# A change to a kernel

A Trainium2 kernel in raw Bass. Each change is traced through the code before it is run; then its result is given, and at the end why.

## The inputs

From the reference program:

~~~python
kernel_name = 'mk_gnn_resnorm_d4_gnn_r64_be6ec7'
~~~

The reference program's inputs, by name, type and shape:

~~~text
x: float32 [50000, 128]
src: int32 [12500]
dst: int32 [12500]
edge_attr_128: float32 [12500, 128]
edge_type_8: int32 [12500]
L0_gnn_W1: float32 [384, 128]
L0_gnn_b1: float32 [128]
L0_gnn_W2: float32 [128, 128]
L0_gnn_b2: float32 [128]
L0_gnn_U1: float32 [256, 128]
L0_gnn_ub1: float32 [128]
L0_gnn_U2: float32 [128, 128]
L0_gnn_ub2: float32 [128]
L0_gnn_gamma: float32 [128]
L0_gnn_beta: float32 [128]
L1_gnn_W: float32 [128, 256]
L1_gnn_b: float32 [128]
L2_gnn_W_rel: float32 [8, 128, 128]
L2_gnn_W_self_w: float32 [128, 128]
L2_gnn_W_self_b: float32 [128]
L3_gnn_W1: float32 [256, 128]
L3_gnn_b1: float32 [128]
L3_gnn_W2: float32 [128, 1]
L3_gnn_b2: float32 [1]
L3_gnn_Wl: float32 [128, 128]
L3_gnn_bl: float32 [128]
~~~

## The kernel

This version passes the check below. Parts that the changes do not touch are left out, as marked.

~~~python
import concourse.bass as bass
from concourse import mybir
from contextlib import ExitStack
F32, BF16, I32, U32 = mybir.dt.float32, mybir.dt.bfloat16, mybir.dt.int32, mybir.dt.uint32
ALU = mybir.AluOpType
ACT = mybir.ActivationFunctionType
N, E, D, R = 50000, 12500, 128, 8
P, T = 125, 4
B = P * T
G = E // B
AW = 132
SINK = B
EPS = 1e-5
TABLES = "natural_log_exp_and_others"
Q = N // G // B
# ... lines 16 to 24 left out
class Banks:
    def __init__(self, m, products, read):
        self.m, self.K, self.read = m, products, read
        self.of = [k % 3 for k in range(products)]
# ... lines 29 to 32 left out
    def free(self, eng, g, k):
        before = max(n for n in range(k - self.K, k) if self.of[n % self.K] == self.of[k])
        if not (isinstance(g, int) and self.K * g + before < 0):
            eng.wait_ge(self.read, self.K * g + before + 1)
def index(ap):
    return bass.IndirectOffsetOnAxis(ap=ap, axis=0)
# ... lines 39 to 42 left out
def allocate(nc, m, ctx, prefix):
    m.spent, m.fresh = m.spent + m.fresh, []
    def sb(name, shape, dt=F32):
        return ctx.enter_context(nc.sbuf_tensor(f"{prefix}_{name}", shape, dt))
# ... lines 47 to 49 left out
    def pool_sem(name):
        return m.ctx.enter_context(nc.semaphore(f"{prefix}_{name}"))
# ... lines 52 to 70 left out
        sb, sem, pool_sem = allocate(nc, m, ctx, "setup")
# ... lines 72 to 147 left out
            pe.wait_ge(raw_in, 48)
            pe.wait_ge(made, 10)
            for i in range(3):
                nc.tensor.transpose(m.pm[0][:, i * D:(i + 1) * D], raw[:, i, :], m.ident[:, :]).then_inc(turned, 1)
class Dedupe:
    def __init__(self, nc, m, sb, sem, lead, width):
# ... lines 154 to 160 stand in the diff
        self.split_part, self.split_done = sem("split_part"), sem("split_done")
        if lead:
            self.early = sb("early", [P, T, P], BF16)
            self.off = sb("off", [P, T])
            self.lidx = [sb(f"lidx{i}", [P, T], U32) for i in range(2)]
            self.early_done, self.cnt_mm = sem("early_done"), sem("cnt_mm")
            self.off_done, self.lidx_done = sem("off_done"), sem("lidx_done")
    def dve_same(self, dve, g, par, ids):
        nc, m = self.nc, self.m
        if self.lead:
            dve.wait_ge(self.lidx_done, g)
# ... lines 172 to 196 stand in the diff
        nc, m = self.nc, self.m
        dve.wait_ge(self.lidx_done, g)
        nc.vector.tensor_tensor(self.off[:, :], m.sink[:, :], self.key[:, :], ALU.subtract).then_inc(self.off_done, 1)
        dve.wait_ge(self.cnt_mm, g + 1)
        dve.wait_ge(self.off_done, 3 * g + 1)
        nc.vector.scalar_tensor_tensor(self.off[:, :], m.pz[0:P, 0:T], 0.5, self.off[:, :], ALU.is_gt,
                                       ALU.mult).then_inc(self.off_done, 1)
        dve.wait_ge(self.off_done, 3 * g + 2)
        nc.vector.tensor_tensor(self.off[:, :], self.off[:, :], self.key[:, :], ALU.add).then_inc(self.off_done, 1)
        dve.wait_ge(self.off_done, 3 * g + 3)
        dve.wait_ge(stored, nth(16, g, par) - 16)
        if not (isinstance(g, int) and g < 2):
# ... lines 209 to 211 left out
    def upper(x):
        return x.bitcast(BF16).rearrange("p t (n h) -> p t n h", h=2)[:, :, :, 1]
    def pool_split(self, pool, g, msg):
        nc = self.nc
        pool.wait_ge(self.sum_mm, g)
        nc.gpsimd.tensor_tensor(self.rest[0][:, :, :], msg, self.upper(msg), ALU.subtract).then_inc(self.split_part, 1)
# ... lines 218 to 224 stand in the diff
        pe.wait_ge(self.sum_copied, 2 * g)
        parts = [self.upper(x) for x in (msg, self.rest[0][:, :, :], self.rest[1][:, :, :])]
        for i in range(T):
# ... lines 228 to 234 stand in the diff
        act.wait_ge(self.sum_mm, g + 1)
        for i in range(2):
            self.nc.scalar.copy(dst[:, 2 * i:2 * i + 2, 0:self.width],
                                self.m.pa[i][0:P, 0:2 * AW].rearrange("p (c n) -> p c n", c=2)[:, :, 0:self.width]
                                ).then_inc(self.sum_copied, 1)
def act_softplus(nc, act, exp_done, n, z, buf, bias):
# ... lines 241 to 247 left out
def edges_mlp(nc, m, a):
    with ExitStack() as ctx:
        sb, sem, pool_sem = allocate(nc, m, ctx, "p0")
# ... lines 251 to 254 left out
        xT = [sb(f"xT{i}", [128, B]) for i in range(7)]
        hid = sb("hid", [128, B])
        dhid = [[sb(f"dhid{i}{q}", [128, B]) for q in range(Q)] for i in range(2)]
        msg = sb("msg", [P, T, AW])
# ... lines 259 to 268 left out
        t_done, t_copied = sem("t_done"), sem("t_copied")
        mm_done, mm_read = sem("mm_done"), sem("mm_read")
        exp_done, ln_done, low_done, prepared = sem("exp_done"), sem("ln_done"), sem("low_done"), sem("prepared")
        sp_began, pool_began = sem("sp_began"), sem("pool_began")
        dd = Dedupe(nc, m, sb, sem, lead=True, width=AW)
        J, K = 7, 10
# ... lines 275 to 283 left out
        def _(sp):
# ... lines 285 to 287 left out
            def load(g, par):
                until(src_in[par], nth(64, g, par) - 64)
                until(dst_in[par], nth(64, g, par) - 64)
                if not (isinstance(g, int) and g < 2):
                    until(dd.same_done, g - 1)
                    until(t_done, J * (g - 1))
# ... lines 294 to 297 left out
                sp.dma_start(dd.krow[par][:, :], a["src"][bass.ds(B * g, B)].partition_broadcast(P)
# ... lines 299 to 303 left out
            def store(g, par, more=True):
# ... lines 305 to 316 left out
                until(dd.lidx_done, g + 1)
                sp.dma_start(m.lead[0][bass.ds(g, 1), :, :].rearrange("g p n -> (g p) n"),
                             dd.lidx[par][:, :].bitcast(I32)).then_inc(lead_stored[par], 16)
# ... lines 320 to 338 left out
        def _(pool):
            clear_spent(pool, m)
            def gather(g, par):
                pool.wait_ge(ids_in[par], nth(48, g, par))
                pool.wait_ge(x_stored[par], nth(16, g, par) - 16)
                if not (isinstance(g, int) and g < 2):
                    pool.wait_ge(t_done, J * (g - 1))
                settled(pool, pool_began)
                for s, got in ((0, src_in), (1, dst_in)):
                    for j in range(T):
                        k = T * s + j
                        pool.indirect_dma_start(out=gx[par][:, k, :], out_offset=None, in_=a["x"][:, :],
                                                in_offset=index(ids[par][:, k:k + 1].bitcast(U32))
                                                ).then_inc(got[par], 16)
            def scatter(g, par):
                pool.wait_ge(dd.lidx_done, g + 1)
                pool.wait_ge(dd.sum_copied, 2 * (g + 1))
                pool.wait_ge(summed, 64 * g)
                settled(pool, pool_began)
                for j in range(T):
                    pool.indirect_dma_start(out=m.table[0][:, :], out_offset=index(dd.lidx[par][:, j:j + 1]),
                                            in_=out[par][:, j, :], in_offset=None, compute_op=ALU.add
                                            ).then_inc(summed, 16)
            def split(g):
                pool.wait_ge(mm_read, K * g + 4 + 1)
                dd.pool_split(pool, g, msg[:, :, :])
            def turn(g, par, more=True):
                split(g)
                if more:
                    gather(g + 2, par)
                scatter(g, par)
# ... lines 370 to 372 left out
            turn(0, 0)
            with pool.Fori(1, G - 2, 2) as g:
                turn(g, 1)
                turn(g + 1, 0)
            turn(G - 2, 1, False)
            turn(G - 1, 0, False)
            pool.wait_ge(summed, 64 * G)
        @block.tensor
        def _(pe):
            def turn(g, par, k, tiles):
                pe.wait_ge(t_copied, J * g + k + 1)
                bank = m.pt[(par * J + k) % 2]
                for j in range(T):
                    last = nc.tensor.transpose(bank[:, j * P:(j + 1) * P], tiles(j), m.ident[0:P, 0:P])
                last.then_inc(t_done, 1)
            def node_hidden(g, k):
                q = NODE[k]
                pe.wait_ge(t_copied, J * g + 3 + q + 3)
                banks.free(pe, g, k)
                nc.tensor.matmul(banks.bank(k)[:, 0:B], m.u1[:, 0, :], xT[3 + q][:, :], start=True,
                                 stop=True).then_inc(mm_done, 1)
            def node_output(g, par, q):
# ... lines 395 to 397 left out
                nc.tensor.matmul(banks.bank(6 + q)[:, 0:B], m.u2[:, :], dhid[par][q][:, :], start=True,
                                 stop=True).then_inc(mm_done, 1)
            def first_turns(g, par):
                pe.wait_ge(src_in[par], nth(64, g, par))
                turn(g, par, 0, lambda j: gx[par][:, j, :])
                pe.wait_ge(dst_in[par], nth(64, g, par))
                turn(g, par, 1, lambda j: gx[par][:, T + j, :])
                pe.wait_ge(ea_in[par], nth(16, g, par))
                turn(g, par, 2, lambda j: ea[par][:, j, :])
                pe.wait_ge(dx_in[par], nth(32, g, par))
                turn(g, par, 3, lambda j: dx[par][:, j, :])
            def step(g, par):
                pe.wait_ge(t_copied, J * g + 2 + 3)
                banks.free(pe, g, 0)
                for c in range(3):
                    last = nc.tensor.matmul(banks.bank(0)[:, 0:B], m.w1[:, c, :], xT[c][:, :], start=(c == 0),
                                            stop=(c == 2))
                last.then_inc(mm_done, 1)
                turn(g, par, 4, lambda j: dx[par][:, T + j, :])
                node_hidden(g, 1)
                turn(g, par, 5, lambda j: dx[par][:, 2 * T + j, :])
# ... lines 419 to 425 stand in the diff
                nc.tensor.matmul(banks.bank(4)[0:P, :], m.ones3[:, 0:P], m.b2row[:, :], start=True, stop=False)
                for j in range(T):
                    last = nc.tensor.matmul(banks.bank(4)[0:P, j * D:(j + 1) * D], hid[:, j * P:(j + 1) * P], m.w2[:, :],
                                            start=False, stop=(j == T - 1))
                last.then_inc(mm_done, 1)
                node_hidden(g, 5)
                if not (isinstance(g, int) and g == G - 1):
# ... lines 433 to 444 stand in the diff
            act.sem_inc(t_copied, 2)
            def copy(g, par, k):
                act.wait_ge(t_done, J * g + k + 1)
                if not (isinstance(g, int) and g == 0):
                    used = 0 if k < 3 else [n for n in NODE if NODE[n] == k - 3][0]
                    act.wait_ge(mm_done, K * (g - 1) + used + 1)
                nc.scalar.copy(xT[k][:, :], m.pt[(par * J + k) % 2][:, 0:B]).then_inc(t_copied, 1)
            def softplus(g, k, buf, bias):
                act.wait_ge(mm_done, K * g + k + 1)
                act_softplus(nc, act, exp_done, 5 * g + HID[k] + 1, banks.bank(k)[:, 0:B], buf, bias
                             ).then_inc(ln_done, 1)
            def sums(g, par):
                if not (isinstance(g, int) and g < 2):
                    act.wait_ge(summed, 64 * (g - 1))
                dd.act_sum(act, g, out[par])
            def step(g, par):
                if not (isinstance(g, int) and g == 0):
                    act.wait_ge(mm_done, K * (g - 1) + 4 + 1)
                softplus(g, 0, hid[:, :], m.b_b1)
                act.wait_ge(h_stored[par], nth(64, g, par) - 64)
                copy(g, par, 4)
                softplus(g, 1, dhid[par][0][:, :], m.b_ub1)
                copy(g, par, 5)
                softplus(g, 2, dhid[par][1][:, :], m.b_ub1)
                copy(g, par, 6)
                if not (isinstance(g, int) and g == 0):
# ... lines 471 to 473 left out
                if not (isinstance(g, int) and g == G - 1):
                    for k in range(4):
                        copy(g + 1, 1 - par, k)
            for k in range(4):
                copy(0, 0, k)
# ... lines 479 to 481 left out
        def _(dve):
            nc.vector.memset(msg[:, :, D:AW], 0.0).then_inc(prepared, 1)
            dve.wait_ge(prepared, 1)
            nc.vector.memset(msg[:, :, D:D + 1], 1.0).then_inc(prepared, 1)
            def finish(g, k, buf, bias):
                dve.wait_ge(ln_done, 5 * g + HID[k] + 1)
                dve_softplus(nc, dve, low_done, 5 * g + HID[k] + 1, banks.bank(k)[:, 0:B], buf, bias
                             ).then_inc(mm_read, 1)
            def step(g, par):
# ... lines 491 to 494 left out
                dve.wait_ge(mm_done, K * g + 5)
                dve.wait_ge(dd.sum_mm, g)
                nc.vector.tensor_copy(msg[:, :, 0:D], banks.bank(4)[0:P, :].rearrange("p (t n) -> p t n", t=T)
                                      ).then_inc(mm_read, 1)
                dve.wait_ge(ids_in[par], nth(48, g, par))
                dd.dve_same(dve, g, par, ids[par][:, 0:T])
                finish(g, 5, dhid[par][3][:, :], m.b_ub1)
                for q in range(Q):
                    if q == 3:
                        dd.dve_lead(dve, g, par, lead_stored[par], summed)
                    dve.wait_ge(mm_done, K * g + 7 + q)
                    nc.vector.bn_stats(m.stats[:, bass.ds(Q * g + q, 1), :].rearrange("p a b -> p (a b)"),
                                       banks.bank(6 + q)[:, 0:B]).then_inc(mm_read, 1)
            each_step(dve, step)
def nodes_mlp(nc, m, a):
    with ExitStack() as ctx:
        sb, sem, pool_sem = allocate(nc, m, ctx, "p1")
# ... lines 512 to 515 left out
        xT = [sb(f"xT{i}", [128, B]) for i in range(4)]
        h1 = [[sb(f"h1{i}{e}", [128, B]) for e in range(2)] for i in range(2)]
        h0 = sb("h0", [128, B])
# ... lines 519 to 526 left out
        t_done, t_copied = sem("t_done"), sem("t_copied")
        mm_done, mm_read = sem("mm_done"), sem("mm_read")
# ... lines 529 to 532 left out
        J, K = 4, 5
# ... lines 534 to 538 left out
        def _(sp):
# ... lines 540 to 542 left out
            def load(g, par):
                if not (isinstance(g, int) and g < 2):
                    until(ga_in[par], nth(128, g, par) - 128)
                    until(t_done, J * (g - 1))
# ... lines 547 to 578 left out
        def _(pool):
            clear_spent(pool, m)
            def step(g, par):
                pool.wait_ge(ids_in[par], nth(32, g, par))
                if not (isinstance(g, int) and g < 2):
                    pool.wait_ge(t_done, J * (g - 1))
                    pool.wait_ge(deg_done, g - 1)
                settled(pool, pool_began)
                for k in range(2 * T):
                    pool.indirect_dma_start(out=ga[par][:, k, :], out_offset=None, in_=m.table[0][:, :],
                                            in_offset=index(ids[par][:, k:k + 1].bitcast(U32))).then_inc(ga_in[par], 16)
# ... lines 590 to 605 left out
        def _(pe):
            def turn(g, k, tiles):
                pe.wait_ge(t_copied, J * g + k + 1)
                for j in range(T):
                    last = nc.tensor.transpose(m.pt[k % 2][:, j * P:(j + 1) * P], tiles(j), m.ident[0:P, 0:P])
                last.then_inc(t_done, 1)
            def hidden(g, k, x, sums=None):
                banks.free(pe, g, k)
                last = nc.tensor.matmul(banks.bank(k)[:, 0:B], m.u1[:, 0, :], xT[x][:, :], start=True, stop=sums is None)
                if sums is not None:
                    last = nc.tensor.matmul(banks.bank(k)[:, 0:B], m.u1[:, 1, :], xT[sums][:, :], start=False, stop=True)
                last.then_inc(mm_done, 1)
            def output(g, k, hid):
# ... lines 619 to 623 left out
                last.then_inc(mm_done, 1)
# ... lines 625 to 633 left out
            def step(g, par):
                pe.wait_ge(xs_in[par], nth(16, g, par))
                turn(g, 0, lambda j: xs[par][:, j, :])
                pe.wait_ge(ga_in[par], nth(128, g, par))
                turn(g, 1, lambda j: ga[par][:, j, 0:D])
                pe.wait_ge(t_copied, J * g + 0 + 3)
                hidden(g, 0, 0)
                turn(g, 2, lambda j: xs[par][:, T + j, :])
                pe.wait_ge(t_copied, J * g + 1 + 3)
                hidden(g, 1, 0, 1)
                turn(g, 3, lambda j: ga[par][:, T + j, 0:D])
                pe.wait_ge(t_copied, J * g + 3 + 3)
                hidden(g, 2, 2, 3)
                if not (isinstance(g, int) and g == 0):
# ... lines 648 to 653 left out
        def _(act):
            nc.scalar.preload_act_table_set(TABLES)
            act.sem_inc(t_copied, 2)
            def copy(g, k):
                act.wait_ge(t_done, J * g + k + 1)
                act.wait_ge(mm_done, K * g)
                nc.scalar.copy(xT[k][:, :], m.pt[k % 2][:, 0:B]).then_inc(t_copied, 1)
            def softplus(g, k, buf):
                act.wait_ge(mm_done, K * g + k + 1)
                act_softplus(nc, act, exp_done, 3 * g + k + 1, banks.bank(k)[:, 0:B], buf, m.b_ub1).then_inc(ln_done, 1)
            def step(g, par):
                copy(g, 0)
                copy(g, 1)
                softplus(g, 0, h0[:, :])
                act.wait_ge(h_stored[par], nth(32, g, par) - 32)
                copy(g, 2)
                softplus(g, 1, h1[par][0][:, :])
                copy(g, 3)
# ... lines 672 to 674 left out
        def _(dve):
            def finish(g, k, buf):
                dve.wait_ge(ln_done, 3 * g + k + 1)
                dve_softplus(nc, dve, low_done, 3 * g + k + 1, banks.bank(k)[:, 0:B], buf, m.b_ub1).then_inc(mm_read, 1)
# ... lines 679 to 682 left out
            def step(g, par):
# ... lines 684 to 688 left out
                if not (isinstance(g, int) and g == 0):
# ... lines 690 to 695 left out
                dve.wait_ge(mm_done, K * g + 4)
                nc.vector.tensor_copy(base[:, :, :], u0).then_inc(mm_read, 1)
                dve.wait_ge(mm_done, K * g + 5)
# ... lines 699 to 705 left out
        sb, sem, pool_sem = allocate(nc, m, ctx, "bn")
# ... lines 707 to 763 left out
def layers(nc, m, a, phase, out):
    plan = dense_plan(phase)
    S = len(plan)
    with ExitStack() as ctx:
        sb, sem, pool_sem = allocate(nc, m, ctx, f"l{phase}")
        ends = [("end", e) for e in range(2)]
        nodes = [("node", s, l) for s in range(S) for l in (3, 2, 1, 0)]
        if S == 2:
            units = [ends[0]] + nodes[0:4] + [ends[1]] + nodes[4:8]
        elif S == 1:
            units = ends + nodes
        else:
            units = ends
        U = len(units)
        def turns_of(u):
# ... lines 779 to 802 stand in the diff
                    if late:
                        order += late.pop(0)
        if late:
            order += late.pop(0)
# ... lines 807 to 815 stand in the diff
        ids = [sb(f"ids{i}", [P, 2 * T], I32) for i in range(2)]
        xs = [sb(f"xs{i}", [P, 2 * T, D]) for i in range(2)]
        xo = [sb(f"xo{i}", [P, 2 * T, D]) for i in range(2)]
        if phase > 1:
            ga = [sb(f"ga{i}", [P, 2 * T, AW]) for i in range(2)]
            factor = sb("factor", [P, 2, 2 * T])
        if phase in (2, 4):
            deg = [sb(f"deg{i}", [P, 2 * T]) for i in range(2)]
        if phase == 1:
            hs = [[sb(f"hs{i}{e}", [128, B]) for e in range(2)] for i in range(2)]
# ... lines 826 to 829 left out
        if phase == 3:
            hid = sb("hid", [128, B])
# ... lines 832 to 834 left out
        xT = {t: sb(f"xT{i}", [128, B]) for i, t in enumerate(jobs)}
        if phase < 4:
            if phase > 1:
                msg = sb("msg", [P, T, AW])
            sums = [sb(f"sums{i}", [P, T, AW]) for i in range(2)]
        rows = [sb(f"rows{i}", [P, 2 * T], I32) for i in range(2)]
        st, mv = sb("st", [P, U, T, 6]), sb("mv", [P, U, T, 2])
        logv, rstd, bias = (sb(x, [P, U, T]) for x in ("logv", "rstd", "bias"))
# ... lines 843 to 848 left out
        nx_in = [sem(f"nx_in{i}") for i in range(2)] if S else None
        n_stored = [sem(f"n_stored{i}") for i in range(2)] if S else None
# ... lines 851 to 853 left out
        t_done, t_copied = sem("t_done"), sem("t_copied")
        mm_done, mm_read = sem("mm_done"), sem("mm_read")
# ... lines 856 to 862 left out
        dd = Dedupe(nc, m, sb, sem, lead=(phase == 2), width=width) if phase < 4 else None
# ... lines 864 to 882 left out
        def message(par):
            return xo[par][:, T:2 * T, :] if phase == 1 else msg[:, :, :]
        def count(seq, item, g):
            return len(seq) * g + seq.index(item) + 1
        def read(item, g):
            return K * g + prods.index(item) + 1 if item in prods else J * g + jobs.index(item) + 3
        def bank_of(item):
            return banks.bank(prods.index(item))
        def nodes_wait(eng, g, par, u):
            p = slot_par(u[1], par)
            if S == 2:
# ... lines 894 to 898 left out
        def _(sp):
# ... lines 900 to 906 left out
            def load(g, par):
                if not (isinstance(g, int) and g < 2):
                    until(mm_read, read(("end", 1), g - 2))
                    if phase < 4:
                        until(dd.same_done, g - 1)
# ... lines 912 to 915 left out
                if phase < 4:
                    keys = a["dst" if phase == 2 else "src"]
                    sp.dma_start(dd.krow[par][:, :], keys[bass.ds(B * g, B)].partition_broadcast(P)
# ... lines 919 to 928 left out
            def load_rows(g, par):
                if phase == 2:
                    return
                if not (isinstance(g, int) and g < 2):
                    until(summed, (128 if phase == 4 else 64) * (g - 1))
                for e in range(2 if phase == 4 else 1):
                    sp.dma_start(rows[par][:, T * e:T * (e + 1)], whole(m.lead[e], g)).then_inc(rows_in[par], 16)
# ... lines 936 to 939 left out
            def store_nodes(g, s, par):
                if phase == 1:
                    at = (g - 2, 1) if s == 0 else (g - 1, 0)
                elif isinstance(g, int) and g < 3:
                    at = {2: ((G - 2, 1), (G - 1, 0), (G - 1, 1)), 3: tuple((G - 3 + i, 2) for i in range(3))}[phase][g]
                else:
                    at = (g - 3, phase)
                until(x_done, count(normed, ("node", s, 3), g))
                if phase > 1 or not (isinstance(g, int) and (g < 1 or (g < 2 and s == 0))):
                    p = slot_par(s, par)
                    sp.dma_start(whole(oq[at[1]], at[0]), flat(m.xb[4][1 - p][:, :, :])).then_inc(n_stored[p], 16)
                else:
                    sp.sem_inc(n_stored[slot_par(s, par)], 16)
            def step(g, par, nodes_next, load_next):
# ... lines 954 to 959 left out
                if S == 2:
# ... lines 961 to 964 left out
                until(x_done, count(normed, ("end", 1), g))
                if phase < 4:
                    sp.dma_start(whole(m.state[phase], g), flat(xo[par][:, :, :])).then_inc(x_stored[par], 16)
                if S:
                    store_nodes(g, S - 1, par)
                    next_nodes(S - 1)
                if phase == 2:
                    until(dd.lidx_done, g + 1)
                    sp.dma_start(whole(m.lead[1], g), dd.lidx[par][:, :].bitcast(I32)).then_inc(lead_stored[par], 16)
                if not (isinstance(g, int) and (g == 0 or g == G - 1)):
                    load_rows(g + 1, 1 - par)
            ahead = 2 if S == 1 else 1
# ... lines 977 to 980 left out
            for g in range(ahead if S else 0):
                for s in range(S):
                    load_nodes(g, s, g % 2)
            def one(g, par):
                nodes_next = ahead if S and g + ahead < G else None
# ... lines 986 to 988 left out
            with sp.Fori(4, G - 3, 2) as g:
                step(g, 0, ahead if S else None, True)
                step(g + 1, 1, ahead if S else None, True)
# ... lines 992 to 998 left out
            for p in range(2 if S else 0):
                sp.wait_ge(n_stored[p], 16 * sum(slot_par(s, g % 2) == p for g in range(G) for s in range(S)))
# ... lines 1001 to 1003 left out
        def _(pool):
            clear_spent(pool, m)
            def gather(g, par, e):
                pool.wait_ge(ids_in[par], nth(IDS, g, par))
                if not (isinstance(g, int) and g < 2):
                    pool.wait_ge(mm_read, read(("end", 1), g - 2))
                settled(pool, pool_began)
                for k in range(T * e, T * e + T):
                    pool.indirect_dma_start(out=ga[par][:, k, :], out_offset=None, in_=m.table[phase - 1][:, :],
                                            in_offset=index(ids[par][:, k:k + 1].bitcast(U32))).then_inc(ga_in[par], 16)
            def scatter(g, par):
                pool.wait_ge(dd.sum_copied, 2 * (g + 1))
                if phase == 2:
                    pool.wait_ge(dd.lidx_done, g + 1)
# ... lines 1018 to 1021 left out
                for j in range(T):
                    at = dd.lidx[par][:, j:j + 1] if phase == 2 else rows[par][:, j:j + 1].bitcast(U32)
                    pool.indirect_dma_start(out=m.table[phase][:, :], out_offset=index(at), in_=sums[par][:, j, :],
                                            in_offset=None, compute_op=ALU.add).then_inc(summed, 16)
            def finals(g, par, e):
                pool.wait_ge(x_done, count(normed, ("end", e), g))
# ... lines 1028 to 1030 left out
                for k in range(T * e, T * e + T):
                    pool.indirect_dma_start(out=out[:, :], out_offset=index(rows[par][:, k:k + 1].bitcast(U32)),
                                            in_=xo[par][:, k, :], in_offset=None, bounds_check=N - 1,
                                            oob_is_err=False).then_inc(summed, 16)
            def split(g, par):
                if phase == 1:
                    pool.wait_ge(x_done, count(normed, ("end", 1), g))
                    dd.pool_split(pool, g, xo[par][:, T:2 * T, :])
                else:
                    pool.wait_ge(msg_done, g + 1)
                    dd.pool_split(pool, g, msg[:, :, :])
            def turn(g, par, more=True):
                if phase == 4:
                    for e in range(2):
                        finals(g - 1, 1 - par, e)
                        if more:
                            gather(g + 2, par, e)
                    return
                split(g - 1, 1 - par)
                scatter(g - 1, 1 - par)
                if phase > 1 and more:
                    gather(g + 2, par, 0)
                    gather(g + 2, par, 1)
# ... lines 1054 to 1057 left out
            turn(1, 1)
            turn(2, 0)
            with pool.Fori(3, G - 2, 2) as g:
                turn(g, 1)
                turn(g + 1, 0)
            turn(G - 2, 1, False)
            turn(G - 1, 0, False)
# ... lines 1065 to 1073 left out
        def _(pe):
            def turn(g, par, job):
                kind, u = job
                if kind == "msg":
                    pe.wait_ge(x_done, count(normed, ("end", u), g))
                    tiles = xo[par][:, T * u:T * (u + 1), :]
                elif kind == "sum":
                    pe.wait_ge(pre_done, g + 1)
                    tiles = ga[par][:, T * u[1]:T * (u[1] + 1), 0:D]
                elif kind == "emb":
                    pe.wait_ge(pre_done, g + 1)
                    tiles = emb[:, T * u[1]:T * (u[1] + 1), :]
                else:
                    if u[0] == "end":
                        pe.wait_ge(xs_in[par], nth(XS, g, par))
                    elif u[1] == 0:
                        if not (isinstance(g, int) and g == 0):
                            pe.wait_ge(x_done, count(normed, ("node", S - 1, u[2] - 1), g - 1))
                    else:
                        pe.wait_ge(x_done, count(normed, ("node", 0, u[2] - 1), g))
                    tiles = x_of(u, par)[0]
                pe.wait_ge(t_copied, J * g + jobs.index(job) + 1)
                bank = m.pt[(par * J + jobs.index(job)) % 2]
                for j in range(T):
                    last = nc.tensor.transpose(bank[:, j * P:(j + 1) * P], tiles[:, j, :], m.ident[0:P, 0:P])
                last.then_inc(t_done, 1)
            def product(g, item):
                banks.free(pe, g, prods.index(item))
                return bank_of(item)
            def y(g, par, u):
                l = layer_of(u)
                if l == 0:
                    if u[0] == "end":
                        pe.wait_ge(xs_in[par], nth(XS, g, par))
                        lhs = hs[par][u[1]]
                    else:
                        nodes_wait(pe, g, par, u)
                        lhs = m.hb[slot_par(u[1], par)]
                    pairs = [(lhs, m.u2s[:, :])]
                else:
                    w = {1: m.l1w[:, 0, :], 2: m.l2w[:, :], 3: m.wl[:, :]}[l]
                    pairs = [(xT[t], m.l1w[:, 1, :] if t[0] == "sum" else w) for t in turns_of(u)]
                    pe.wait_ge(t_copied, read(turns_of(u)[-1], g))
# ... lines 1117 to 1119 left out
                for i, (lhs, w) in enumerate(pairs):
                    for j in range(T):
                        last = nc.tensor.matmul(bank[0:P, j * D:(j + 1) * D], lhs[:, j * P:(j + 1) * P], w,
                                                start=False, stop=(i == len(pairs) - 1 and j == T - 1))
                last.then_inc(mm_done, 1)
            def step(g, par):
# ... lines 1126 to 1137 stand in the diff
                        bank = product(g, ("rel", j, h))
                        nc.tensor.matmul(bank[0:P, :], xT[("msg", 0)][:, j * P:(j + 1) * P],
                                         m.wrel[:, 4 * h:4 * h + 4, :].rearrange("p r n -> p (r n)"),
                                         start=True, stop=True).then_inc(mm_done, 1)
                    elif kind == "z":
                        pe.wait_ge(t_copied, read(("msg", 1), g))
                        bank = product(g, ("z",))
                        for e in range(2):
                            last = nc.tensor.matmul(bank[:, 0:B], m.v1[:, e, :], xT[("msg", e)][:, :], start=(e == 0),
                                                    stop=(e == 1))
                        last.then_inc(mm_done, 1)
                    elif kind == "logit":
                        pe.wait_ge(mm_read, read(("z",), g))
                        pe.wait_ge(gate_arg, g)
                        for j in range(T):
# ... lines 1153 to 1165 stand in the diff
                act.wait_ge(bias_done, U * g + n + 1)
                for j in range(T):
                    last = nc.scalar.activation(o[:, j, :], o[:, j, :], ACT.Identity, bias=bias[:, n, j:j + 1],
                                                scale=rstd[:, n, j:j + 1])
                last.then_inc(x_done, 1)
# ... lines 1171 to 1182 stand in the diff
                        nc.scalar.activation(logv[:, n, :], mv[:, n, :, 1], ACT.Ln, bias=m.eps[0:P, :]).then_inc(log_done, 1)
                        act.wait_ge(log_done, U * g + n + 1)
                        nc.scalar.activation(rstd[:, n, :], logv[:, n, :], ACT.Exp, scale=-0.5).then_inc(rstd_done, 1)
                    elif kind == "norm":
                        norm(g, par, arg[0])
                    elif kind == "last" and not (isinstance(g, int) and g == 0):
                        norm(g - 1, 1 - par, units[-1])
                    elif kind == "logit":
                        act.wait_ge(gate_arg, g + 1)
                        nc.scalar.activation(gate[:, :], gate[:, :], ACT.Exp, scale=-1.0).then_inc(gate_exp, 1)
                    elif kind == "sum" and not (isinstance(g, int) and g == 0):
                        copy_sums(g - 1, 1 - par)
            def copy_sums(g, par):
                if not (isinstance(g, int) and g < 2):
                    act.wait_ge(summed, 64 * (g - 1))
                dd.act_sum(act, g, sums[par])
# ... lines 1199 to 1204 stand in the diff
            if phase < 4:
                copy_sums(G - 1, 0)
        @block.vector
        def _(dve):
            if phase in (2, 3):
                nc.vector.memset(msg[:, :, D:AW], 0.0).then_inc(msg_part, 1)
                dve.wait_ge(msg_part, 1)
            if phase == 2:
                nc.vector.memset(msg[:, :, D:D + 1], 1.0).then_inc(msg_part, 1)
# ... lines 1214 to 1216 left out
            def prepare(g, par):
# ... lines 1218 to 1237 left out
                elif phase == 3:
# ... lines 1239 to 1241 left out
                elif phase == 4:
# ... lines 1243 to 1248 left out
                    dve.wait_ge(t_done, J * g)
# ... lines 1250 to 1257 left out
            def y(g, par, u):
# ... lines 1259 to 1261 left out
                dve.wait_ge(mm_done, count(prods, u, g))
                if u[0] == "end":
                    dve.wait_ge(xs_in[par], nth(XS, g, par))
                    dve.wait_ge(x_stored[par], nth(16, g, par) - 16) if phase < 4 else None
                    if phase == 4 and not (isinstance(g, int) and g < 2):
                        dve.wait_ge(summed, 128 * (g - 1))
                    if phase == 1 and not (isinstance(g, int) and g < 2):
                        dve.wait_ge(dd.sum_mm, g - 1)
                else:
                    if u[2] == 0:
                        nodes_wait(dve, g, par, u)
                    if u[2] == 3:
                        if S == 2:
# ... lines 1275 to 1277 left out
                    else:
                        if u[1] == 0:
                            dve.wait_ge(t_done, J * g)
                        else:
                            dve.wait_ge(t_done, count(jobs, ("x", ("node", 0, u[2] + 1)), g))
# ... lines 1283 to 1291 left out
                        dve.wait_ge(y_part, 2 * g + u[1] + 1)
                    nc.vector.scalar_tensor_tensor(o, bank, 0.0, x, ALU.max, ALU.add).then_inc(mm_read, 1)
            def norm(g, u):
                n = units.index(u)
                dve.wait_ge(rstd_done, U * g + n + 1)
                nc.vector.scalar_tensor_tensor(bias[:, n, :], mv[:, n, :, 0], -1.0, rstd[:, n, :], ALU.mult,
# ... lines 1298 to 1304 stand in the diff
                            dve.wait_ge(msg_part, 5 * g + 3)
                            nc.vector.tensor_tensor(kmask[:, :, :], kindf[:, :].unsqueeze(2).to_broadcast([P, T, R]),
# ... lines 1307 to 1313 stand in the diff
                        if phase == 2:
                            dd.dve_lead(dve, g, par, lead_stored[par], summed)
                    elif kind == "y":
                        y(g, par, arg[0])
                    elif kind == "stat":
                        u, n = arg[0], units.index(arg[0])
# ... lines 1320 to 1324 left out
                        dve.wait_ge(st_done, U * g + n + 1)
# ... lines 1326 to 1329 left out
                    elif kind == "norm":
                        norm(g, arg[0])
                    elif kind == "bias":
                        norm(g, units[-1])
                    elif kind == "prepare" and not (isinstance(g, int) and g == G - 1):
                        dve.wait_ge(mm_read, read(("end", 1), g))
                        prepare(g + 1, 1 - par)
                    elif kind == "rel":
                        j, h = arg
                        item = ("rel", j, h)
                        bank = bank_of(item)[0:P, :].rearrange("p (r n) -> p r n", r=4)
                        dve.wait_ge(mm_done, count(prods, item, g))
# ... lines 1342 to 1349 left out
                        if h == 1:
                            dve.wait_ge(mm_read, read(item, g))
                            if j == 0:
                                dve.wait_ge(dd.sum_mm, g)
                            ins = nc.vector.tensor_reduce(msg[:, j, 0:D], prod[j % 2][:, :, :].rearrange("p r n -> p n r"),
                                                          mybir.AxisListType.X, ALU.add)
                            ins.then_inc(msg_done if j == T - 1 else msg_part, 1)
                    elif kind == "z":
                        bank = bank_of(("z",))[:, 0:B]
                        dve.wait_ge(mm_done, count(prods, ("z",), g))
                        dve.wait_ge(logit_mm, g)
                        nc.vector.tensor_scalar(hid[:, :], bank, m.b_v1, 0.0, ALU.add, ALU.max).then_inc(mm_read, 1)
                    elif kind == "logit":
# ... lines 1363 to 1365 left out
                    elif kind == "weigh":
                        dve.wait_ge(gate_exp, g + 1)
                        dve.wait_ge(dd.sum_mm, g)
# ... lines 1369 to 1372 left out
                        nc.vector.tensor_copy(msg[:, :, D], gate[:, :])
                        dve.wait_ge(x_done, count(normed, ("end", 1), g))
                        for j in range(T):
                            last = nc.vector.tensor_scalar(msg[:, j, 0:D], xo[par][:, T + j, :], gate[:, j:j + 1], None,
# ... lines 1377 to 1380 left out
def drain(nc, m, out):
    with ExitStack() as ctx:
        sb, sem, pool_sem = allocate(nc, m, ctx, "dr")
        units = [(t, l) for t in range(3) for l in range(3, t, -1)]
        xT = [sb(f"xT{i}", [128, B]) for i in range(len(units))]
        st, mv = sb("st", [P, T, 6]), sb("mv", [P, T, 2])
        logv, rstd = sb("logv", [P, T]), sb("rstd", [P, T])
        t_done, t_copied, mm_done, y_done = sem("t_done"), sem("t_copied"), sem("mm_done"), sem("y_done")
# ... lines 1389 to 1396 left out
        def _(sp):
            for n, (t, l) in enumerate(units):
# ... lines 1399 to 1404 left out
        def _(pe):
            for n, (t, l) in enumerate(units):
                bank = m.pt[n % 2]
# ... lines 1408 to 1411 left out
                last.then_inc(t_done, 1)
                pe.wait_ge(t_copied, n + 1)
# ... lines 1414 to 1416 left out
                for j in range(T):
                    last = nc.tensor.matmul(bank[0:P, j * D:(j + 1) * D], xT[n][:, j * P:(j + 1) * P], w, start=False,
                                            stop=(j == T - 1))
                last.then_inc(mm_done, 1)
        @block.scalar
        def _(act):
            nc.scalar.preload_act_table_set(TABLES)
            for n, (t, l) in enumerate(units):
                act.wait_ge(t_done, n + 1)
                nc.scalar.copy(xT[n][:, :], m.pt[n % 2][:, 0:B]).then_inc(t_copied, 1)
# ... lines 1427 to 1431 left out
        def _(dve):
            for n, (t, l) in enumerate(units):
                x, o = x_of(t, l)
                bank = m.pm[n % 2][0:P, :].rearrange("p (t n) -> p t n", t=T)
                dve.wait_ge(mm_done, n + 1)
# ... lines 1437 to 1457 left out
def program(nc, a, out):
# ... lines 1459 to 1461 left out
    with ExitStack() as ctx:
        m.ctx = ctx
        sb, sem, pool_sem = allocate(nc, m, ctx, "all")
# ... lines 1465 to 1467 left out
        m.before = sb("before", [P, P], BF16)
# ... lines 1469 to 1478 left out
        m.hb = [sb(f"hb{i}", [128, B]) for i in range(2)]
# ... lines 1480 to 1483 left out
        m.pt = [ctx.enter_context(nc.psum_tensor(f"pt{i}", [128, 512], F32)) for i in range(2)]
# ... lines 1485 to 1488 left out
        def dram(name, shape, dt=F32):
            return nc.dram_tensor(name, shape, dt, kind=KIND).ap()
        m.table = [dram(f"table{i}", (N + SINK, AW)) for i in range(4)]
        m.state = [dram(f"state{i}", (G, P, 2 * T * D)) for i in range(4)]
        m.hidden = dram("hidden", (Q * G, 128, B))
        m.slot_hidden = dram("slot_hidden", (2 * G, 128, B))
        m.lead = [dram(f"lead{i}", (G, P, T), I32) for i in range(2)]
# ... lines 1496 to 1500 left out
        for phase in (1, 2, 3):
# ... lines 1502 to 1509 left out
def kernel(**inputs):
# ... lines 1511 to 1516 left out
    for name in _INS:
        arr = _np.ascontiguousarray(inputs[name])
        arrays[f"in_{name}"] = arr
        args[name] = nc.dram_tensor(f"in_{name}", arr.shape, _mybir.dt.from_np(arr.dtype), kind="ExternalInput").ap()
    out = nc.dram_tensor("out_0", (N, D), _mybir.dt.float32, kind="ExternalOutput").ap()
# ... lines 1522 to 1524 left out
~~~

## The check

Each version is built for the chip and then run in the instruction-level simulator with its race detector on. The run must end, and the outputs must be finite and agree with the reference within bounds. A version can fail by a data race, a semaphore race, a deadlock, NaN or inf, wrong values, a read of memory that it has not written, or a refusal by the build. The simulator fills memory that was never written with NaN and refuses most reads of bytes that still belong to an earlier tile.

## Change 1, to the kernel above

~~~diff
--- before.py
+++ after.py
@@ -154,7 +154,7 @@
         self.nc, self.m, self.lead, self.width = nc, m, lead, width
         self.krow = [sb(f"krow{i}", [P, B], I32) for i in range(2)]
         self.key = sb("key", [P, T])
-        self.same = sb("same", [P, T, B], BF16)
+        self.same = [sb(f"same{i}", [P, T, B], BF16) for i in range(2)]
         self.rest = [sb(f"rest{i}", [P, T, width]) for i in range(2)]
         self.key_done, self.same_done = sem("key_done"), sem("same_done")
         self.sum_mm, self.sum_copied = sem("sum_mm"), sem("sum_copied")
@@ -172,25 +172,26 @@
         dve.wait_ge(self.same_done, g)
         nc.vector.tensor_copy(self.key[:, :], ids).then_inc(self.key_done, 1)
         dve.wait_ge(self.key_done, g + 1)
-        dve.wait_ge(self.sum_mm, g)
+        if not (isinstance(g, int) and g < 2):
+            dve.wait_ge(self.sum_mm, g - 1)
         for j in range(T):
-            last = nc.vector.tensor_scalar(self.same[:, j, :], self.krow[par][:, :], self.key[:, j:j + 1], None,
+            last = nc.vector.tensor_scalar(self.same[par][:, j, :], self.krow[par][:, :], self.key[:, j:j + 1], None,
                                            ALU.is_equal)
         last.then_inc(self.same_done, 1)
         if self.lead:
             dve.wait_ge(self.same_done, g + 1)
             dve.wait_ge(self.cnt_mm, g)
             for j in range(T):
-                last = nc.vector.tensor_tensor(self.early[:, j, :], self.same[:, j, j * P:(j + 1) * P],
+                last = nc.vector.tensor_tensor(self.early[:, j, :], self.same[par][:, j, j * P:(j + 1) * P],
                                                m.before[:, :], ALU.mult)
             last.then_inc(self.early_done, 1)
-    def pe_count(self, pe, g):
+    def pe_count(self, pe, g, par):
         nc, m = self.nc, self.m
         pe.wait_ge(self.early_done, g + 1)
         pe.wait_ge(self.lidx_done, g)
         for i in range(T):
             for j in range(i + 1):
-                lhs = self.early[:, i, :] if i == j else self.same[:, j, i * P:(i + 1) * P]
+                lhs = self.early[:, i, :] if i == j else self.same[par][:, j, i * P:(i + 1) * P]
                 last = nc.tensor.matmul(m.pz[0:P, i:i + 1], lhs, m.onesb[0:P, 0:1], start=(j == 0), stop=(j == i))
         last.then_inc(self.cnt_mm, 1)
     def dve_lead(self, dve, g, par, stored, summed):
@@ -218,7 +219,7 @@
         pool.wait_ge(self.split_part, g + 1)
         nc.gpsimd.tensor_tensor(self.rest[1][:, :, :], self.rest[0][:, :, :], self.upper(self.rest[0][:, :, :]),
                                 ALU.subtract).then_inc(self.split_done, 1)
-    def pe_sum(self, pe, g, msg):
+    def pe_sum(self, pe, g, par, msg):
         nc, m, w = self.nc, self.m, self.width
         pe.wait_ge(self.same_done, g + 1)
         pe.wait_ge(self.split_done, g + 1)
@@ -228,7 +229,7 @@
             for j in range(T):
                 for n, x in enumerate(parts):
                     last = nc.tensor.matmul(m.pa[i // 2][0:P, (i % 2) * AW:(i % 2) * AW + w],
-                                            self.same[:, j, i * P:(i + 1) * P], x[:, j, :],
+                                            self.same[par][:, j, i * P:(i + 1) * P], x[:, j, :],
                                             start=(j + n == 0), stop=(j == T - 1 and n == 2))
         last.then_inc(self.sum_mm, 1)
     def act_sum(self, act, g, dst):
@@ -419,7 +420,7 @@
                 node_hidden(g, 2)
                 turn(g, par, 6, lambda j: dx[par][:, 3 * T + j, :])
                 if not (isinstance(g, int) and g == 0):
-                    dd.pe_sum(pe, g - 1, msg[:, :, :])
+                    dd.pe_sum(pe, g - 1, 1 - par, msg[:, :, :])
                 node_hidden(g, 3)
                 pe.wait_ge(mm_read, K * g + 0 + 1)
                 banks.free(pe, g, 4)
@@ -433,12 +434,12 @@
                     first_turns(g + 1, 1 - par)
                 node_output(g, par, 0)
                 node_output(g, par, 1)
-                dd.pe_count(pe, g)
+                dd.pe_count(pe, g, par)
                 node_output(g, par, 2)
                 node_output(g, par, 3)
             first_turns(0, 0)
             each_step(pe, step)
-            dd.pe_sum(pe, G - 1, msg[:, :, :])
+            dd.pe_sum(pe, G - 1, 0, msg[:, :, :])
         @block.scalar
         def _(act):
             nc.scalar.preload_act_table_set(TABLES)
@@ -779,24 +780,27 @@
             if u[0] == "node":
                 return [("x", u)] if u[2] else []
             return {1: [], 2: [("x", u), ("sum", u)], 3: [("x", u)], 4: [("emb", u)]}[phase]
-        order, jobs = [], []
+        order = []
         summing = 3 if S == 2 else 2
         late = {1: [], 2: [[("turn", ("msg", 0))]] + [[("rel", j, h)] for j in range(T) for h in range(2)],
                 3: [[("turn", ("msg", 0)), ("turn", ("msg", 1))], [("z",)], [("logit",)], [("weigh",)]],
                 4: []}[phase]
-        order += [("turn", t) for t in turns_of(units[0])]
-        if S:
-            order += [("last",)]
+        if not S:
+            order += [("turn", t) for t in turns_of(units[0])]
         for n, u in enumerate(units):
             if n + 1 < U:
                 order += [("turn", t) for t in turns_of(units[n + 1])]
+            elif S:
+                order += [("ahead",)]
+            if n == 0 and S:
+                order += [("last",)]
             order += [("y", u)]
             if n:
                 order += [("norm", units[n - 1])]
             order += [("stat", u)]
             if phase < 4:
-                order += {0: [("sum",)], 1: [("same",)]}.get(n - summing, [])
-            if phase > 1 and n == min(U - 1, 3):
+                order += [p for at, p in ((0, ("same",)), (summing, ("sum",)), (3, ("count",)), (4, ("lead",))) if at == n]
+            if phase > 1 and n == 1:
                 order += [("prepare",)]
             if n >= 2:
                 for _ in range(2 if phase == 2 else 1):
@@ -807,9 +811,8 @@
         order += [("bias",)] if S else [("norm", units[-1])]
         for piece in late:
             order += piece
-        order += [("count",), ("lead",)]
-        jobs = [t for kind, *t in order if kind == "turn"]
-        jobs = [t[0] for t in jobs]
+        early = turns_of(units[0]) if S else []
+        jobs = early + [p[1] for p in order if p[0] == "turn"]
         prods = [p[1] if p[0] == "y" else p for p in order if p[0] in ("y", "rel", "z")]
         J, K = max(len(jobs), 1), len(prods)
         normed = units
@@ -1126,12 +1129,15 @@
                 for kind, *arg in order:
                     if kind == "turn":
                         turn(g, par, arg[0])
+                    elif kind == "ahead" and not (isinstance(g, int) and g == G - 1):
+                        for job in early:
+                            turn(g + 1, 1 - par, job)
                     elif kind == "y":
                         y(g, par, arg[0])
                     elif kind == "count" and phase == 2:
-                        dd.pe_count(pe, g)
+                        dd.pe_count(pe, g, par)
                     elif kind == "sum" and not (isinstance(g, int) and g == 0):
-                        dd.pe_sum(pe, g - 1, message(1 - par))
+                        dd.pe_sum(pe, g - 1, 1 - par, message(1 - par))
                     elif kind == "rel":
                         j, h = arg
                         pe.wait_ge(t_copied, read(("msg", 0), g))
@@ -1153,13 +1159,22 @@
                             last = nc.tensor.matmul(m.pz[0:P, j:j + 1], hid[:, j * P:(j + 1) * P], m.v2[:, :],
                                                     start=True, stop=True)
                         last.then_inc(logit_mm, 1)
+            for job in early:
+                turn(0, 0, job)
             each_step(pe, step)
             if phase < 4:
-                dd.pe_sum(pe, G - 1, message(0))
+                dd.pe_sum(pe, G - 1, 0, message(0))
         @block.scalar
         def _(act):
             nc.scalar.preload_act_table_set(TABLES)
             act.sem_inc(t_copied, 2)
+            def copy(g, par, job):
+                k = jobs.index(job)
+                act.wait_ge(t_done, J * g + k + 1)
+                if not (isinstance(g, int) and g == 0):
+                    user = job[1] if job[0] != "msg" else ("z",) if phase == 3 else prods[-1]
+                    act.wait_ge(mm_done, count(prods, user, g - 1))
+                nc.scalar.copy(xT[job][:, :], m.pt[(par * J + k) % 2][:, 0:B]).then_inc(t_copied, 1)
             def norm(g, par, u):
                 n = units.index(u)
                 o = x_of(u, par)[1]
@@ -1171,12 +1186,10 @@
             def step(g, par):
                 for kind, *arg in order:
                     if kind == "turn":
-                        k = jobs.index(arg[0])
-                        act.wait_ge(t_done, J * g + k + 1)
-                        if not (isinstance(g, int) and g == 0):
-                            user = arg[0][1] if arg[0][0] != "msg" else ("z",) if phase == 3 else prods[-1]
-                            act.wait_ge(mm_done, count(prods, user, g - 1))
-                        nc.scalar.copy(xT[arg[0]][:, :], m.pt[(par * J + k) % 2][:, 0:B]).then_inc(t_copied, 1)
+                        copy(g, par, arg[0])
+                    elif kind == "ahead" and not (isinstance(g, int) and g == G - 1):
+                        for job in early:
+                            copy(g + 1, 1 - par, job)
                     elif kind == "stat":
                         n = units.index(arg[0])
                         act.wait_ge(mv_done, U * g + n + 1)
@@ -1199,6 +1212,8 @@
             if phase == 1:
                 for i in range(2):
                     nc.scalar.copy(sums[i][:, :, D:AW], m.zero[0:P, 0:T * (AW - D)].rearrange("p (t n) -> p t n", t=T))
+            for job in early:
+                copy(0, 0, job)
             each_step(act, step)
             if S:
                 norm(G - 1, 0, units[-1])
@@ -1298,7 +1313,7 @@
                                                ALU.mult).then_inc(bias_done, 1)
             def step(g, par):
                 for kind, *arg in order:
-                    if kind == "sum":
+                    if kind == "same":
                         if phase == 2:
                             dve.wait_ge(ids_in[par], nth(IDS, g, par))
                             nc.vector.tensor_copy(kindf[:, :], kinds[par][:, :]).then_inc(msg_part, 1)
@@ -1307,7 +1322,6 @@
                                                     m.relation[:, :].unsqueeze(1).to_broadcast([P, T, R]),
                                                     ALU.is_equal).then_inc(msg_part, 1)
                             dve.wait_ge(msg_part, 5 * g + 4)
-                    elif kind == "same":
                         dve.wait_ge(ids_in[par], nth(IDS, g, par))
                         dd.dve_same(dve, g, par, ids[par][:, T:2 * T] if phase == 2 else ids[par][:, 0:T])
                     elif kind == "lead":
~~~

### Trace

1. The hunks in order.
- `same` becomes two bf16 buffers `[P, T, B]`.
- `dve_same` writes `same[par]` and waits `sum_mm >= g - 1` from g = 2, where it waited `sum_mm >= g`. `early` reads `same[par]`.
- `pe_count` and `pe_sum` take a parity, and all their callers pass one.
- In `layers`, the turns of `units[0]` leave `order` when S is nonzero and run as `early`. They run for tile 0 before the loop, and for g + 1 at `("ahead",)`.
- `last` moves behind the turns of `units[1]`. `same` goes to n = 0, `sum` stays at n = `summing`, `count` goes to 3, `lead` to 4, and `prepare` to n = 1.
- `jobs = early + ...`, which numbers `t_done`, `t_copied` and the `pt` banks.
- ACT gains `copy` and its prologue.
- The `kindf`/`kmask` work moves into `same`.

2. Can `same[par]` be overwritten while `pe_sum` reads it? At g = 0 and 1 the buffers are fresh. At g = 2 the DVE waits `sum_mm >= 1`, which is `pe_sum(0)` finished on `same[0]`. At g = 13 it waits 12, so `pe_sum(11)` on `same[1]` is done. At g = 24 it waits 23, which is `pe_sum(22)`. The readers use `pe_sum(pe, g - 1, 1 - par, ...)`, and the tail uses `G - 1 = 24` with parity 0. The parities agree.

3. `pe_count` also reads `same`, and `cnt_mm` is waited only after the new write. For tile g the earlier reader of that buffer is `pe_count(g-2)`. `dve_same(g-1)` already waited `cnt_mm >= g - 1`, and `dve_lead(g-1)` waited `cnt_mm >= g`, both earlier in the DVE stream. `early` is single, and its write waits `cnt_mm >= g`. Closed.

4. What else rested on the removed `sum_mm >= g`? Phase 0's `msg` copy has its own `dve.wait_ge(dd.sum_mm, g)`. Phase 2's `rel` waits it at j = 0, and phase 3's `weigh` waits it. Phase 1 reads `xo[par]` as the message, and y waits `sum_mm >= g - 1`, enough for two buffers. `rest` is guarded on the pool by `pool.wait_ge(self.sum_mm, g)`. None of these loses its wait.

5. The `krow` and `kinds` reload: `load` waits `same_done >= g - 1`, which is tile g-2's `same`. `kindf` reads `kinds[par]` right before `dve_same` and is waited through `msg_part`, so `same_done` still covers it. The `msg_part` count starts at 2 from the memsets; `kindf` makes 3 and `kmask` 4. The `rel` pieces with h = 1 add one for each j = 0..2. That is 5 per tile, so at tile g `kindf` yields 5g+3, as waited. All `rel` reads of the old `kmask` precede it in the DVE stream, and each `rel` piece with h = 1 waits `mm_read` for its own multiply. The Trainium skill calls that queue strict FIFO but says a read after write needs a semaphore; `msg_part >= 5g+4` supplies it.

6. Job order. The printed unit lists and slot formulas suggest S = 2 in phase 1, 1 in phases 2 and 3, and 0 in phase 4; `dense_plan` is left out. Phase 1 has `early = []` because `turns_of` an end is empty. Phase 2, with units e0, e1, n3, n2, n1, n0, has early x and sum of e0 (k = 0, 1), then x and sum of e1, three node turns and one msg turn, so J = 8. Does any turn come behind `ahead`? `ahead` stands at n = 5. The msg turn pops at n = 2, and the node turns come by n = 3. Phase 3's msg turns are also its first late piece. PE issue order therefore equals the `jobs` order.

7. Banks: with J even, job J-1 uses `pt[1]` and the next tile's job 0 uses `pt[0]`. With J odd and par 0, the last uses 0 and the next uses `J % 2 = 1`; with par 1, the last uses 1 and the next 0. The two-bank rotation holds. The prologue turns wait `t_copied >= 1` and `2`, met by `sem_inc(t_copied, 2)`. The ACT prologue copies jobs 0 and 1, giving 4, and `y(0, e0)` waits `1 + 3 = 4`.

8. Is xT of an early job overwritten too soon? `copy(g+1)` waits `mm_done >= count(prods, ("end",0), g)`, which is the reader in tile g. PE issues that at n = 0, before `ahead`. No race.

9. Does `ahead` deadlock? `turn(g+1)` for sum waits `pre_done >= g + 2`, from `prepare(g+1)` at DVE n = 1 of step g. That follows y(e1, g), so its `mm_read` wait is met. It needs the gather of g+1, issued by pool `turn(g-1)` after `split(g-2)` and `scatter(g-2)`. These need `sum_copied >= 2(g-1)`, which ACT gives in step g-1, and `lidx_done >= g-1`. All are behind step g. `xs_in` of g+1 is loaded with the wait on e1 of g-1. The exact SP position is left out, but the gather already needs that tile's ids. At G-1 both PE and ACT skip.

10. `last` behind the turns of `units[1]`: phase 1's `units[1]` is node(0,3), whose turn waits `x_done` of node(1,2) of g-1, not of the last unit. Node(0,1), which does need the last unit, is turned at n = 2, after `last`. In phases 2 and 3 `units[1]` is e1, which needs nothing of it. No cycle.

11. Count and lead in phase 2: `pe_count(g)` at n = 3 waits `early_done >= g+1` from n = 0 and `lidx_done >= g` from step g-1. `dve_lead(g)` at n = 4 waits `cnt_mm >= g+1`. Its store wait concerns tile g-2. If the left-out lines wait `summed`, `scatter(g-2)` needs ACT's copy in step g-1. `pz` is used by `logit` only in phase 3, where no count runs.

12. DVE y waits `t_done >= J*g` before reusing a node buffer. All J turns of g-1 come before the J*g mark, and early turns of g are now inside step g-1 but counted after it. Phase 4 keeps its turns in `order`, and its `prepare` stays at n = 1 with `emb` guarded by `t_done >= J*(g+1)`; both turns precede y(e0). Closed.

13. Space grows by 4 * 500 * 2 = 4000 bytes per partition. The printed phase 2 buffers come to well under half the partition, so this is small. Operand kinds are unchanged.

14. No fault follows from the printed lines. The riskiest new access is the early turn of tile g+1, reading `ga[1-par]` during step g; it is closed by `pe.wait_ge(pre_done, g + 1)` taken at g+1 with `prepare` moved to n = 1. The reuse of `same[par]` is closed by `dve.wait_ge(self.sum_mm, g - 1)`. The remaining doubt is in unprinted SP and `prepare` lines. The forecast is a pass.

Verdict before the run: it passes the check (chance of passing: 85 in 100).

### Result

The version passed the check.

## Why change 1 passed

A near version failed with a data race:

~~~text
RaceCondition: Single-core race (core 0)
READ(l2_kinds0) without proper synchronization with prior op WRITE(l2_kinds0) that updates l2_ids_in0 to 128, but this READ only waited on l2_ids_in0 >= 64. The prior op is SDMA packets on HWDGE queue of SP (qSPDynamicHW) engines 0,1,2,3,4 (#942 on engine 0).
Prior Instruction I-6912 :  SP DMACopy out=[dt.int32@l2_kinds0_set:[[4, 125], [1, 4], [1, 1]]] in=[dt.int32@in_edge_type_8_set+1000:[[1, 125], [125, 4], [1, 1]]] queue=qSPDynamicHW mode=Copy oob_is_err=True cce_op=AluOpType.bypass single_packet=False ant_dge_precooked=True  update:S[l2_ids_in0]+=16
[cut]
~~~

From that version to this one:

~~~diff
--- before.py
+++ after.py
@@ -1314,5 +1314,5 @@
             def step(g, par):
                 for kind, *arg in order:
-                    if kind == "sum":
+                    if kind == "same":
                         if phase == 2:
                             dve.wait_ge(ids_in[par], nth(IDS, g, par))
@@ -1323,5 +1323,4 @@
                                                     ALU.is_equal).then_inc(msg_part, 1)
                             dve.wait_ge(msg_part, 5 * g + 4)
-                    elif kind == "same":
                         dve.wait_ge(ids_in[par], nth(IDS, g, par))
                         dd.dve_same(dve, g, par, ids[par][:, T:2 * T] if phase == 2 else ids[par][:, 0:T])
~~~

The easiest thing to break was the reload of `kinds[par]` in phase 2. The printed part of `load(g, par)` waits for `mm_read` of `("end", 1)` of tile g-2 and for `same_done >= g - 1`. Neither names the DVE read of `kinds`. By these printed waits, that read is protected only if it finishes before one of those two increments of its own tile.

Here the `kindf` copy stands at the head of the `same` piece. `dve.wait_ge(msg_part, 5 * g + 3)` waits for it before `dd.dve_same` issues, so `same_done >= g + 1` proves the read finished.

The near version moved `same` to n = 0 but left the copy under `sum`, at n = 2 in phase 2 if S = 1, as the printed slots suggest. There `same_done` of tile 0 and the y of `("end", 1)` at n = 1 both precede the read. SP could load tile 2 into `kinds0`.

The message names this pair: the write from `in_edge_type` at +1000, which is 2 * 500, takes `l2_ids_in0` to 128, while the read waited only for 64. The two differing hunks move exactly that read. Before the change, `sum` stood one unit ahead of `same`, so `same_done` covered the read. The rule, that a reload needs a wait implying its last reader on another engine finished, comes from the message and the code. The simulator pass settles nothing about the chip.

The trace in hindsight. The forecast was right. Step 5 decided it: it tied the `kinds` reload to `same_done` and saw that `kindf` is read and waited before `dve_same`. Its count holds: 2 from the memsets, then `kindf`, `kmask` and three `rel` adds, 5 per tile.

Step 6 took S from slot formulas because `dense_plan` is left out. Steps 9, 11 and 14 leaned on unprinted SP, `dve_lead` and `prepare` lines. The pass settles those doubts for the simulator only. Step 14 named the early `ga[1-par]` turn as the riskiest access; the near run shows that the `kinds` read was at least as exposed.

To carry over. When a piece whose semaphore releases a buffer reload moves earlier in a step, list every buffer that reload overwrites and check that each one's last read still completes before that increment or another one that the reload waits for.
